# A change to a kernel

A Trainium2 kernel in Tile for eight cores. Each change is traced through the code before it is run; then its result is given, and at the end why.

## The inputs

From the reference program:

~~~python
kernel_name = 'mk_hybrid_d1_jaxref_r8_379b2b'
~~~

The reference program's inputs, by name, type and shape, before any split over the cores:

~~~text
L0_attn_a_x: bfloat16 [4, 512, 128]
L0_attn_a_Wq: bfloat16 [128, 128]
L0_attn_a_Wk: bfloat16 [128, 128]
L0_attn_a_Wv: bfloat16 [128, 128]
L0_attn_a_Wo: bfloat16 [128, 128]
L0_attn_a_bo: bfloat16 [128]
L0_attn_b_A: bfloat16 [256, 16]
L0_attn_b_Bm: bfloat16 [256, 16]
L0_attn_b_Cm: bfloat16 [16, 256]
L0_attn_b_Dv: bfloat16 [256]
L0_attn_b_W_dt: bfloat16 [256, 1]
L0_attn_b_conv_w: bfloat16 [256, 1, 3]
L0_attn_b_W_in: bfloat16 [512, 128]
L0_attn_b_W_out: bfloat16 [128, 256]
L0_ffn_Wg: bfloat16 [8, 128]
L0_ffn_bg: bfloat16 [8]
L0_ffn_bias: bfloat16 [8]
L0_ffn_W1: bfloat16 [8, 512, 128]
L0_ffn_b1: bfloat16 [8, 512]
L0_ffn_W2: bfloat16 [8, 128, 512]
L0_ffn_b2: bfloat16 [8, 128]
L0_ffn_Ws1: bfloat16 [512, 128]
L0_ffn_bs1: bfloat16 [512]
L0_ffn_Ws2: bfloat16 [128, 512]
L0_ffn_bs2: bfloat16 [128]
~~~

## The kernel

This version passes the check below.

~~~python
import ml_dtypes
import numpy as np
from concourse import bass, mybir
from concourse.kernels.custom_comms.operand import DstId, remote_transfer
from concourse.libnrt import (
    PhysicalAddress,
    get_dma_mask_from_physical,
    logical_to_physical_core_id,
)
BF = mybir.dt.bfloat16
F32 = mybir.dt.float32
AF = mybir.ActivationFunctionType
OP = mybir.AluOpType
AX = mybir.AxisListType
EPS = 1e-5
THR = 1.0
K_ID, K_NEG, K_HM, K_DM, K_N = 0, 128, 256, 272, 288
C_I0, C_I1, C_COS1, C_SIN1, C_N1 = 0, 128, 256, 768, 1280
D_COS2, D_SIN2, D_SOB, D_SPA, D_SOA, D_SPB, D_SIG, D_N2 = 0, 384, 768, 770, 772, 774, 776, 784
SLOTS = ((3, 1), (0, 1), (2, 0), (3, 2), (1, 0))
def input_shard_spec():
    return {"L0_attn_a_x": (("core_a", "core_b"), None, None)}
def build_consts():
    k = np.zeros((128, K_N), np.float32)
    k[:, K_ID : K_ID + 128] = np.eye(128)
    k[:, K_NEG : K_NEG + 128] = np.tril(np.full((128, 128), -80000.0), -1)
    for h in range(16):
        k[h * 8 : h * 8 + 8, K_HM + h] = 1
        for o in (0, 8):
            k[(64 if h < 8 else 0) + h % 8 + o, K_DM + h] = 1
    c1 = np.zeros((2, 128, C_N1), np.float32)
    c2 = np.zeros((2, 128, D_N2), np.float32)
    inv = 1.0 / 10000.0 ** (np.arange(0, 8, 2, dtype=np.float32) / 8)
    for s in range(2):
        c1[s, :, C_I0 : C_I0 + 128] = np.eye(128) * (1 - s)
        c1[s, :, C_I1 : C_I1 + 128] = np.eye(128) * s
        def table(fn, slots):
            pos = np.concatenate([SLOTS[i][s] * 128 + np.arange(128, dtype=np.float32) for i in slots])
            return fn(pos[None, :] * inv[(np.arange(128) % 8) // 2][:, None])
        c1[s, :, C_COS1 : C_COS1 + 512] = table(np.cos, (0, 1, 1, 2))
        c1[s, :, C_SIN1 : C_SIN1 + 512] = table(np.sin, (0, 1, 1, 2))
        c2[s, :, D_COS2 : D_COS2 + 384] = table(np.cos, (3, 3, 4))
        c2[s, :, D_SIN2 : D_SIN2 + 384] = table(np.sin, (3, 3, 4))
        if s == 0:
            c2[s, 0, D_SPA + 1] = 1
            c2[s, 1, D_SPB + 0] = 1
        else:
            c2[s, 1, D_SPA + 0] = 1
            c2[s, 0, D_SPB + 1] = 1
            c2[s, 0, D_SOB + 1] = 1
            c2[s, 127, D_SOA + 0] = 1
        c2[s, :, D_SIG] = s
        c2[s, :, D_SIG + 1] = 1 - s
    cv = lambda a: a.astype(ml_dtypes.bfloat16)
    return cv(k), cv(c1.reshape(256, C_N1)), cv(c2.reshape(256, D_N2))
def send_arms(tc):
    for arm in tc.SwitchCoreId([mybir.EngineType.Pool], n=512):
        rank = arm.logical % 8
        base = arm.logical - rank
        def to(r, base=base, arm=arm):
            dst = logical_to_physical_core_id(base + r, arm.node_id_4, trn_type="TRN2")
            pa = PhysicalAddress.from_phys(dst)
            src = logical_to_physical_core_id(arm.logical, arm.node_id_4, trn_type="TRN2")
            mask = get_dma_mask_from_physical(src, dst)
            return DstId(rid=pa.rid, pnc=pa.pnc), [1 << b for b in range(16) if mask >> b & 1]
        yield rank, to
def kernel(tc, ins, outs):
    nc = tc.nc
    x = ins["L0_attn_a_x"]
    out = outs[0]
    P = lambda n: ins["L0_attn_a_" + n]
    S = lambda n: ins["L0_attn_b_" + n]
    Fi = lambda n: ins["L0_ffn_" + n]
    k0, k1, k2 = build_consts()
    kc0 = nc.inline_tensor(k0, "kc0")
    kc1 = nc.inline_tensor(k1, "kc1")
    kc2 = nc.inline_tensor(k2, "kc2")
    ydr = nc.dram_tensor("ydr", [4, 512, 128], BF)
    V, A, G, T, SP = nc.vector, nc.scalar, nc.gpsimd, nc.tensor, nc.sync
    with (
        tc.manual_schedule(),
        tc.sbuf_pool(name="w", bufs=1) as wp,
        tc.sbuf_pool(name="t", bufs=2) as tp,
        tc.sbuf_pool(name="h", bufs=5) as hp,
        tc.sbuf_pool(name="p", bufs=4) as pp_,
        tc.psum_pool(name="big", bufs=2) as pbig,
        tc.psum_pool(name="sa0", bufs=1) as psa0,
        tc.psum_pool(name="sa1", bufs=1) as psa1,
        tc.psum_pool(name="sb0", bufs=1) as psb0,
        tc.psum_pool(name="sb1", bufs=1) as psb1,
    ):
        cnt = [0]
        def big():
            cnt[0] += 1
            return pbig.tile([128, 1024], F32, name=f"big{cnt[0]}", tag="big")
        turn = [0, 0]
        def sm(j, dt=F32):
            cnt[0] += 1
            skip(j)
            k = turn[j]
            return ((psa0, psa1), (psb0, psb1))[j][k].tile(
                [128, 512 if dt == F32 else 1024], dt, name=f"s{cnt[0]}", tag=f"s{j}{k}"
            )
        def skip(j):
            turn[j] = 1 - turn[j]
        def W(shape, dt, name):
            return wp.tile(shape, dt, name=name)
        def mm(o, l, r, st=True, sp=True):
            return T.matmul(o, lhsT=l, rhs=r, start=st, stop=sp, skip_group_check=True)
        xb = W([128, 4, 128], BF, "xb")
        kc = W([128, K_N], BF, "kc")
        c1 = W([128, C_N1], BF, "c1")
        c2 = W([128, D_N2], BF, "c2")
        wT = W([128, 4, 128], BF, "wT")
        W1T = W([128, 9, 512], BF, "W1T")
        W2T = W([128, 4, 9, 128], BF, "W2T")
        WinT = W([128, 512], BF, "WinT")
        w0 = W([128, 9, 512], BF, "w0")
        WoutT = W([128, 2, 128], BF, "WoutT")
        CmT = W([128, 2, 16], BF, "CmT")
        SP.dma_start(out=xb[:], in_=x[0].rearrange("(b p) d -> p b d", p=128))
        for i, n in enumerate(("Wq", "Wk", "Wv")):
            SP.dma_start_transpose(out=wT[:, i : i + 1, :], in_=P(n)[:, :])
        SP.dma_start_transpose(out=W1T[:, 8:9, :], in_=Fi("Ws1")[:, :])
        SP.dma_start_transpose(
            out=W1T[:, 0:8, :].rearrange("p e h -> p (e h)").unsqueeze(1),
            in_=Fi("W1")[:, :, :].rearrange("e h d -> (e h) d"),
        )
        SP.dma_start_transpose(out=wT[:, 3:4, :], in_=P("Wo")[:, :])
        SP.dma_start_transpose(out=W2T[:, :, 8, :], in_=Fi("Ws2")[:, :])
        for a in range(3):
            SP.dma_start(
                out=w0[:, 3 * a : 3 * a + 3, :].rearrange("p e h -> p (e h)"),
                in_=W1T[0:1, 3 * a : 3 * a + 3, :].rearrange("p e h -> p (e h)").unsqueeze(1).to_broadcast([1, 128, 1536]),
            )
        SP.dma_start_transpose(out=WinT[:].unsqueeze(1), in_=S("W_in")[:, :])
        SP.dma_start_transpose(out=WoutT[:], in_=S("W_out")[:, :])
        SP.dma_start_transpose(out=CmT[:], in_=S("Cm")[:, :])
        SP.dma_start_transpose(
            out=W2T[:, :, 0:8, :].rearrange("p a e d -> p a (e d)"),
            in_=Fi("W2")[:, :, :].rearrange("e d h -> (e d) h"),
        )
        s_ = A.partition_id() & 1
        A.dma_start(out=c1[:], in_=kc1[bass.ds(s_ * 128, 128), :])
        A.preload_act_table(AF.Exp)
        A.dma_start(out=c2[:], in_=kc2[bass.ds(s_ * 128, 128), :])
        G.dma_start(out=kc[:], in_=kc0[:, :])
        boB = W([128, 128], BF, "boB")
        G.dma_start(out=boB[:], in_=P("bo")[:].partition_broadcast(128))
        Wgn = W([8, 128], BF, "Wgn")
        G.dma_start(out=Wgn[:], in_=Fi("Wg")[:, :])
        gb = W([8, 2], BF, "gb")
        G.dma_start(out=gb[:, 0:1], in_=Fi("bg")[:].unsqueeze(1))
        G.dma_start(out=gb[:, 1:2], in_=Fi("bias")[:].unsqueeze(1))
        mhalf = W([128, 4], F32, "mhalf")
        V.memset(mhalf[:], -0.5)
        wz = W([128, 512], BF, "wz")
        V.memset(wz[:], 0.0)
        warm = sm(1)
        def keep_warm(n, to=None):
            for _ in range(n):
                mm((to or warm)[:, 0:512], wz[:, 0:128], wz[:])
        keep_warm(9)
        b2z = W([128, 128], BF, "b2z")
        V.memset(b2z[:], 0.0)
        CmZ = W([128, 2, 256], BF, "CmZ")
        V.memset(CmZ[:], 0.0)
        Va = W([128, 5, 16, 9], BF, "Va")
        V.memset(Va[:, 0:3, :, 8:9], 1.0)
        QA = W([128, 16, 256], BF, "QA")
        QB = W([128, 16, 128], BF, "QB")
        KL = W([128, 256], BF, "KL")
        KH = W([128, 2, 256], BF, "KH")
        V.memset(QA[64:128, 0:8, :], 0.0)
        V.memset(QB[64:128, 0:8, :], 0.0)
        G.memset(KL[64:128, :], 0.0)
        G.memset(KH[0:64, 1, :], 0.0)
        A.copy(out=QA[0:64, 8:16, :], in_=wz[0:64, 0:256].unsqueeze(1).to_broadcast([64, 8, 256]))
        gram = sm(1)
        for i in range(2):
            mm(gram[:, i * 128 : (i + 1) * 128], wT[:, i, :], wT[:, i, :])
        gsq = W([128, 256], BF, "gsq")
        A.activation(out=gsq[:], in_=gram[:, 0:256], func=AF.Square)
        A.copy(out=QB[0:64, 8:16, :], in_=wz[0:64, 0:128].unsqueeze(1).to_broadcast([64, 8, 128]))
        ST = {}
        def stats_tile(e, tag, nb):
            st = ST[tag] = W([128, nb, 9], F32, f"st{tag}")
            e.memset(st[:], 0.0)
            e.memset(st[:, :, 8:9], 128 * EPS)
        for tag in ("a0", "a1"):
            stats_tile(V, tag, 2)
        def stats(src, nb, tag, between=None):
            st = ST[tag]
            mv = tp.tile([128, nb, 2], F32, name=f"mv{tag}", tag=f"mv{nb}")
            rs = tp.tile([128, nb], F32, name=f"rs{tag}", tag=f"rs{nb}")
            for j in range(nb):
                V.bn_stats(out=st[:, j, 0:6], in_=src[:, j, :])
            if between:
                between()
            for j in range(nb):
                V.bn_aggr(out=mv[:, j, :], in_=st[:, j, :])
            G.tensor_tensor(out=rs[:], in0=mv[:, :, 1], in1=mhalf[:, 0:nb], op=OP.pow)
            return mv, rs
        def normed(dst, src, mv, rs, j):
            return V.tensor_scalar(
                out=dst, in0=src, scalar1=mv[:, j, 0:1], scalar2=rs[:, j : j + 1], op0=OP.subtract, op1=OP.mult
            )
        ident = kc[:, K_ID : K_ID + 128]
        lo = stats(xb[:, 0:2, :], 2, "a0")
        hi = stats(xb[:, 2:4, :], 2, "a1")
        HM = W([128, 16, 128], BF, "HM")
        G.tensor_copy(out=HM[:], in_=kc[:, K_HM : K_HM + 16].unsqueeze(2).to_broadcast([128, 16, 128]))
        AB = W([128, 2, 2, 16], BF, "AB")
        G.dma_start(out=AB[:, 0], in_=S("A")[:, :].rearrange("(a p) n -> p a n", p=128))
        G.dma_start(out=AB[:, 1], in_=S("Bm")[:, :].rearrange("(a p) n -> p a n", p=128))
        Wdt = W([128, 2, 2], BF, "Wdt")
        G.dma_start(out=Wdt[:, 0, :], in_=S("W_dt")[:, :].rearrange("(a p) o -> p (a o)", p=128))
        G.dma_start(out=Wdt[:, 1, :], in_=S("Dv")[:].rearrange("(a p) -> p a", p=128))
        cwB = W([128, 256, 3], BF, "cwB")
        G.dma_start(
            out=cwB[:].rearrange("p e k -> p (e k)"),
            in_=S("conv_w")[:, :, :].rearrange("e o k -> (e o k)").partition_broadcast(128),
        )
        DvB = W([128, 256], BF, "DvB")
        G.dma_start(out=DvB[:], in_=S("Dv")[:].partition_broadcast(128))
        Winn = W([128, 2, 128], BF, "Winn")
        G.dma_start(out=Winn[:], in_=S("W_in")[256:512, :].rearrange("(a p) d -> p a d", p=128))
        xh = W([128, 4, 128], BF, "xh")
        def norm_in(*blocks):
            for b in blocks:
                normed(xh[:, b, :], xb[:, b, :], *(lo, hi)[b // 2], b % 2)
        norm_in(0, 1)
        wR = W([128, 2, 64, 2], BF, "wR")
        wv = wT[:, 0:2, :].rearrange("p w (i two) -> p w i two", two=2)
        V.tensor_scalar(out=wR[:, :, :, 0], in0=wv[:, :, :, 1], scalar1=-1.0, scalar2=None, op0=OP.mult)
        V.tensor_copy(out=wR[:, :, :, 1], in_=wv[:, :, :, 0])
        norm_in(3, 2)
        wq, wk = wT[:, 0, :], wT[:, 1, :]
        wqr, wkr = (wR[:, i].rearrange("p i t -> p (i t)") for i in range(2))
        sg = W([128, 2], F32, "sg")
        V.tensor_copy(out=sg[:], in_=c2[:, D_SIG : D_SIG + 2])
        for i in range(2):
            V.tensor_copy(out=Va[:, 3 + i, :, 8:9], in_=sg[:, i : i + 1].unsqueeze(1).to_broadcast([128, 16, 1]))
        Fq = sm(1)
        for i in range(2):
            mm(Fq[:, i * 16 : (i + 1) * 16], gsq[:, i * 128 : (i + 1) * 128], kc[:, K_HM : K_HM + 16], i == 0, True)
        ones = W([128, 1], BF, "ones")
        V.memset(ones[:], 1.0)
        Fm = W([128, 2, 16], BF, "Fm")
        Fs = W([1, 32], F32, "Fs")
        ok = W([1, 16], F32, "ok")
        safe = W([1, 1], mybir.dt.int32, "safe")
        xs1 = big()
        xs2 = sm(0)
        for i in (1, 0, 2, 3, 4):
            o = xs1[:, i * 128 : (i + 1) * 128] if i < 3 else xs2[:, (i - 3) * 128 : (i - 2) * 128]
            b0, b1 = SLOTS[i]
            mm(o, xh[:, b0, :], c1[:, C_I0 : C_I0 + 128], True, False)
            mm(o, xh[:, b1, :], c1[:, C_I1 : C_I1 + 128], False, True)
        V.tensor_tensor(
            out=Fm[:], in0=Fq[:, 0:32].rearrange("p (i h) -> p i h", i=2),
            in1=kc[:, K_HM : K_HM + 16].unsqueeze(1).to_broadcast([128, 2, 16]), op=OP.mult,
        )
        Ft = sm(1)
        mm(Ft[0:1, 0:32], ones[:], Fm[:].rearrange("p i h -> p (i h)"))
        xT1 = W([128, 384], BF, "xT1")
        xT2 = W([128, 256], BF, "xT2")
        A.copy(out=xT1[:], in_=xs1[:, 0:384])
        V.tensor_copy(out=xT2[:], in_=xs2[:, 0:256])
        V.tensor_copy(out=Fs[:], in_=Ft[0:1, 0:32])
        V.scalar_tensor_tensor(
            out=ok[:], in0=Fs[:, 0:16], scalar=(16.0 / 70.0) ** 4, in1=Fs[:, 16:32], op0=OP.mult, op1=OP.mult
        )
        V.tensor_scalar(out=ok[:], in0=ok[:], scalar1=THR, scalar2=None, op0=OP.is_le)
        V.tensor_reduce(out=safe[:], in_=ok[:], axis=AX.X, op=OP.min)
        qk1 = W([128, 512], BF, "qk1")
        q2 = W([128, 128], BF, "q2")
        pr1, pm1, pq2 = sm(1), big(), big()
        for pp, a, b in ((pr1, wqr, wkr), (pm1, wq, wk)):
            mm(pp[:, 0:256], a, xT1[:, 0:256])
            mm(pp[:, 256:512], b, xT1[:, 128:384])
        for o, a, b in ((0, wqr, wkr), (512, wq, wk)):
            mm(pq2[:, o : o + 128], a, xT2[:, 0:128])
            mm(pq2[:, o + 128 : o + 384], b, xT2[:, 0:256])
        vp = sm(0)
        for i, xv in enumerate((xT1[:, 128:256], xT1[:, 256:384], xT2[:, 0:128], xT2[:, 128:256])):
            mm(vp[:, i * 128 : (i + 1) * 128], xv, wT[:, 2, :])
        vh = lambda i: vp[:, i * 128 : (i + 1) * 128].rearrange("p (h d) -> p h d", h=16)
        r1 = [W([128, 512], BF, f"r1{i}") for i in range(3)]
        r2 = [W([128, 384], BF, f"r2{i}") for i in range(4)]
        A.copy(out=r1[0][:], in_=pr1[:])
        V.tensor_tensor(out=r1[1][:], in0=pm1[:, 0:512], in1=c1[:, C_COS1 : C_COS1 + 512], op=OP.mult)
        safe_r = nc.values_load(
            safe[0:1, 0:1], engines=[mybir.EngineType.PE, mybir.EngineType.DVE],
            skip_runtime_bounds_check_because="only compared with zero",
        )
        V.tensor_tensor(out=r1[2][:], in0=r1[0][:], in1=c1[:, C_SIN1 : C_SIN1 + 512], op=OP.mult)
        V.tensor_tensor(out=qk1[:], in0=r1[1][:], in1=r1[2][:], op=OP.add)
        A.copy(out=r2[0][:], in_=pq2[:, 0:384])
        A.copy(out=r2[1][:], in_=pq2[:, 512:896])
        G.tensor_copy(out=KH[:, 0, :], in_=qk1[:, 256:512])
        def rope2():
            V.tensor_tensor(out=r2[2][:], in0=r2[0][:], in1=c2[:, D_SIN2 : D_SIN2 + 384], op=OP.mult)
            V.tensor_tensor(out=r2[3][:], in0=r2[1][:], in1=c2[:, D_COS2 : D_COS2 + 384], op=OP.mult)
            V.tensor_tensor(out=q2[:], in0=r2[2][:, 0:128], in1=r2[3][:, 0:128], op=OP.add)
            V.tensor_tensor(out=KL[0:64, :], in0=r2[2][0:64, 128:384], in1=r2[3][0:64, 128:384], op=OP.add)
            V.tensor_tensor(out=KH[64:128, 1, :], in0=r2[2][64:128, 128:384], in1=r2[3][64:128, 128:384], op=OP.add)
        def half(h0):
            return slice(0, 64) if h0 < 8 else slice(64, 128)
        def maskA(h0, n):
            r = half(h0)
            V.tensor_tensor(
                out=QA[r, h0 : h0 + n, :].rearrange("p h (b c) -> p h b c", b=2),
                in0=qk1[r, 0:256].rearrange("p (b c) -> p b c", b=2).unsqueeze(1).to_broadcast([64, n, 2, 128]),
                in1=HM[r, h0 : h0 + n, :].unsqueeze(2).to_broadcast([64, n, 2, 128]),
                op=OP.mult,
            )
        def maskB(h0, n):
            r = half(h0)
            V.tensor_tensor(
                out=QB[r, h0 : h0 + n, :], in0=q2[r, :].unsqueeze(1).to_broadcast([64, n, 128]),
                in1=HM[r, h0 : h0 + n, :], op=OP.mult,
            )
        keys = [
            [c[:, i * 128 : (i + 1) * 128] for c in cs for i in range(2)]
            for cs in ((qk1[:, 256:512], KL[:]), (KH[:, 0, :], KH[:, 1, :]))
        ]
        K_A, K_O2, K_B, K_O1 = range(4)
        neg = kc[:, K_NEG : K_NEG + 128]
        def softexp(sp, name):
            pT = pp_.tile([128, 8, 128], BF, name=name, tag="pT")
            A.activation(out=pT[:].rearrange("p u c -> p (u c)"), in_=sp[:], func=AF.Exp, scale=0.125)
            return pT
        def scoresA(g):
            sp = big()
            for i in range(4):
                h = 4 * g + i
                kk = keys[h // 8]
                mm(sp[:, i * 256 : i * 256 + 128], kk[K_A], QA[:, h, 128:256], True, False)
                mm(sp[:, i * 256 : i * 256 + 128], ident, neg, False, True)
                mm(sp[:, i * 256 + 128 : i * 256 + 256], kk[K_O2], QA[:, h, 0:128])
            return sp
        def valuesA(g, pT):
            for i in range(4):
                h = 4 * g + i
                mm(oA[:, :, h, :], pT[:, 2 * i + 1, :], Va[:, 3:5, h, :], g == 0 and i == 0, False)
                mm(oA[:, 0, h, :], pT[:, 2 * i, :], Va[:, 0, h, :], False, True)
        keysB = (K_A, K_B, K_O1)
        def scoresB(g):
            sp = big()
            for i in range(8):
                h, k = divmod(8 * g + i, 3)
                mm(sp[:, i * 128 : (i + 1) * 128], keys[h // 8][keysB[k]], QB[:, h, :], True, k != 1)
                if k == 1:
                    mm(sp[:, i * 128 : (i + 1) * 128], ident, neg, False, True)
            return sp
        def valuesB(g, pT):
            for i in range(8):
                h, k = divmod(8 * g + i, 3)
                mm(oB[:, h, :], pT[:, i, :], Va[:, k, h, :], g == 0 and i == 0, k == 2)
        x1 = W([128, 2, 128], F32, "x1")
        obs = W([128, 16, 9], F32, "obs")
        WgT = W([128, 8], BF, "WgT")
        Wg2 = W([8, 128], BF, "Wg2")
        gc = W([8, 1], F32, "gc")
        def gate_weights():
            V.tensor_copy(out=gc[:], in_=Wgn[:, 0:1])
            V.tensor_scalar(out=Wg2[:], in0=Wgn[:], scalar1=gc[:], scalar2=None, op0=OP.subtract)
            V.tensor_tensor(out=Wg2[:, 0:1], in0=gb[:, 0:1], in1=gb[:, 1:2], op=OP.add)
            pt = sm(0, BF)
            T.transpose(out=pt[:, 0:8], in_=Wg2[:], identity=ident[0:8, 0:8])
            V.tensor_copy(out=WgT[:], in_=pt[:, 0:8])
        A.copy(out=Va[:, 0, :, 0:8], in_=vh(0))
        for i in range(2):
            A.activation(out=Va[:, 3 + i, :, 0:8], in_=vh(1), func=AF.Copy, scale=sg[:, i : i + 1])
        A.copy(out=Va[:, 1:3, :, 0:8], in_=vp[:, 256:512].rearrange("p (b h d) -> p b h d", b=2, h=16))
        def true_max():
            MA = W([128, 256], BF, "MA")
            MB = W([128, 512], BF, "MB")
            for h in range(0, 16, 4):
                maskA(h, 4)
            rope2()
            maskB(0, 8)
            maskB(8, 8)
            pt = sm(1, BF)
            T.transpose(out=pt[:, 0:128], in_=neg, identity=ident)
            V.memset(MB[:], 0.0)
            V.tensor_copy(out=MA[:, 0:128], in_=pt[:, 0:128])
            V.tensor_copy(out=MB[:, 256:384], in_=pt[:, 0:128])
            for o, c in ((MA, 1), (MB, 0)):
                V.tensor_scalar(
                    out=o[:, 128:256], in0=sg[:, c : c + 1].to_broadcast([128, 128]), scalar1=-80000.0, scalar2=None,
                    op0=OP.mult,
                )
            bt = big()
            mx = W([128, 3, 16], F32, "mx")
            for g in range(4):
                for i in range(4):
                    o = bt[:, i * 256 : (i + 1) * 256]
                    mm(o, QA[:, 4 * g + i, 128:256], qk1[:, 256:512], True, False)
                    mm(o, ident, MA[:], False, True)
                V.tensor_reduce(
                    out=mx[:, 0, 4 * g : 4 * g + 4], in_=bt[:].rearrange("p (i c) -> p i c", i=4), axis=AX.X, op=OP.max
                )
            for g in range(8):
                for i in range(2):
                    o = bt[:, i * 512 : (i + 1) * 512]
                    q = QB[:, 2 * g + i, :]
                    mm(o[:, 0:256], q, qk1[:, 256:512], True, False)
                    mm(o[:, 256:512], q, KL[:] if g < 4 else KH[:, 1, :], False, False)
                    mm(o, ident, MB[:], False, True)
                V.tensor_reduce(
                    out=mx[:, 1, 2 * g : 2 * g + 2], in_=bt[:].rearrange("p (i c) -> p i c", i=2), axis=AX.X, op=OP.max
                )
            V.tensor_scalar(out=mx[:, 2, :], in0=mx[:, 0, :], scalar1=sg[:, 0:1], scalar2=None, op0=OP.mult)
            V.scalar_tensor_tensor(
                out=mx[:, 2, :], in0=mx[:, 1, :], scalar=sg[:, 1:2], in1=mx[:, 2, :], op0=OP.mult, op1=OP.add
            )
            MT = W([128, 3, 128], BF, "MT")
            V.memset(MT[:], 0.0)
            for c, h in ((64, 0), (0, 8)):
                V.tensor_scalar(out=MT[:, :, c : c + 8], in0=mx[:, :, h : h + 8], scalar1=-1.0, scalar2=None, op0=OP.mult)
                V.scalar_tensor_tensor(
                    out=MT[:, :, c + 8 : c + 16], in0=mx[:, :, h : h + 8], scalar=-1.0, in1=MT[:, :, c : c + 8],
                    op0=OP.mult, op1=OP.subtract,
                )
            pt = sm(1, BF)
            for i in range(3):
                T.transpose(out=pt[:, i * 128 : (i + 1) * 128], in_=MT[:, i, :], identity=ident)
            for r, h in ((slice(64, 80), slice(0, 8)), (slice(0, 16), slice(8, 16))):
                for i, o in enumerate((QA[:, :, 128:256], QB[:, :, :], QA[:, :, 0:128])):
                    V.tensor_tensor(
                        out=o[r, h, :], in0=pt[r, i * 128 : (i + 1) * 128].unsqueeze(1).to_broadcast([16, 8, 128]),
                        in1=kc[r, K_DM + h.start : K_DM + h.stop].unsqueeze(2).to_broadcast([16, 8, 128]), op=OP.mult,
                    )
            V.memset(qk1[64:80, 256:512], 1.0)
            V.memset(KL[64:80, :], 1.0)
            V.memset(KH[0:16, :, :], 1.0)
        with tc.If(safe_r == 0):
            true_max()
        maskA(0, 2)
        maskA(2, 2)
        sp_next = scoresA(0)
        maskA(4, 4)
        maskA(8, 4)
        maskA(12, 4)
        rope2()
        maskB(0, 8)
        maskB(8, 8)
        ovA = sm(0)
        oA = ovA[:, 0:288].rearrange("p (b h d) -> p b h d", b=2, h=16)
        ovB = sm(1)
        oB = ovB[:, 0:144].rearrange("p (h d) -> p h d", h=16)
        W1p = W([128, 9, 512], BF, "W1p")
        units = [(e, t) for e in range(9) for t in range(4)]
        groups = [units[i : i + 8] for i in range(0, 36, 8)]
        xt = [[W([128, 128], BF, f"xt{f}{j}") for j in range(2)] for f in range(2)]
        wr = [[W([128, 128], BF, f"wr{f}{j}") for j in range(2)] for f in range(2)]
        def frames():
            tags = ("f00", "f01", "s0", "s1", "f10", "f11")
            st = W([128, 6, 9], F32, "stn")
            G.memset(st[:], 0.0)
            G.memset(st[:, :, 8:9], 128 * EPS)
            for i, tag in enumerate(tags):
                ST[tag] = st[:, i : i + 1, :]
            for f in range(2):
                for j in range(2):
                    G.memset(xt[f][j][:, 0:1], 1.0)
                    G.memset(wr[f][j][:], 0.0)
                    G.memset(wr[f][j][:, 8:9], 1.0)
        def post_attn(j):
            rec = tp.tile([128, 16, 1], F32, name=f"rec{j}", tag="rec")
            at = tp.tile([128, 128], BF, name=f"at{j}", tag="at")
            if j == 0:
                o = oA[:, 0]
            else:
                tot = W([128, 16, 9], F32, "tot")
                V.tensor_tensor(out=tot[:], in0=oB, in1=obs[:], op=OP.add)
                o = tot[:]
            V.reciprocal(out=rec[:], in_=o[:, :, 8:9])
            V.tensor_tensor(
                out=at[:].rearrange("p (h d) -> p h d", h=16), in0=o[:, :, 0:8], in1=rec[:].to_broadcast([128, 16, 8]),
                op=OP.mult,
            )
            if j == 0:
                V.tensor_copy(out=obs[:], in_=oA[:, 1])
            yield
            pt = sm(j, BF)
            T.transpose(out=pt[:, 0:128], in_=at[:], identity=ident)
            atT = tp.tile([128, 128], BF, name=f"atT{j}", tag="atT")
            V.tensor_copy(out=atT[:], in_=pt[:, 0:128])
            yield
            po = sm(j)
            b0, b1 = SLOTS[3 if j else 1]
            mm(po[:, 0:128], c1[:, C_I0 : C_I0 + 128], xb[:, b0, :], True, False)
            mm(po[:, 0:128], c1[:, C_I1 : C_I1 + 128], xb[:, b1, :], False, False)
            mm(po[:, 0:128], atT[:], wT[:, 3, :], False, True)
            V.tensor_tensor(out=x1[:, j, :], in0=po[:, 0:128], in1=boB[:], op=OP.add)
        class FFN:
            def __init__(self, f, j, xin, xout):
                self.f, self.j, self.xin, self.xout = f, j, xin, xout
                self.tag = f"{f}{j}"
                self.hs, self.hb, self.po = {}, {}, {}
                self.side = []
            def norm(self):
                f, j = self.f, self.j
                mv, rs = stats(self.xin[:, j : j + 1, :], 1, "f" + self.tag)
                yield
                normed(xt[f][j][:, 1:128], self.xin[:, j, 1:128], mv, rs, 0)
                yield
                pt = sm(j, BF)
                T.transpose(out=pt[:, 0:128], in_=xt[f][j][:], identity=ident)
                self.xT = W([128, 128], BF, f"xT{self.tag}")
                V.tensor_copy(out=self.xT[:], in_=pt[:, 0:128])
            def logits(self):
                j = self.j
                lg = sm(j)
                mm(lg[:, 0:8], self.xT[:], WgT[:])
                self.ls = tp.tile([128, 8], F32, name=f"ls{self.tag}", tag="ls")
                self.m8 = tp.tile([128, 8], F32, name=f"m8{self.tag}", tag="m8")
                V.tensor_copy(out=self.ls[:], in_=lg[:, 0:8])
                V.max(out=self.m8[:], in_=self.ls[:])
            def gates_a(self):
                self.th = th = tp.tile([128, 8], F32, name=f"th{self.tag}", tag="th")
                A.activation(out=th[:], in_=self.ls[:], func=AF.Tanh, scale=0.5)
            def gates_parts(self):
                f, j, th = self.f, self.j, self.th
                self.wf = W([128, 8], F32, f"wf{self.tag}")
                self.sum = W([128, 128], F32, f"acc{self.tag}")
                V.tensor_scalar(out=th[:], in0=th[:], scalar1=0.5, scalar2=0.5, op0=OP.mult, op1=OP.add)
                yield
                V.scalar_tensor_tensor(
                    out=self.wf[:], in0=self.ls[:], scalar=self.m8[:, 1:2], in1=th[:], op0=OP.is_ge, op1=OP.mult
                )
                yield
                V.tensor_copy(out=wr[f][j][:, 0:8], in_=self.wf[:])
            def gates(self):
                for _ in self.gates_parts():
                    pass
            def gates_T(self):
                f, j = self.f, self.j
                pw = sm(1 - j, BF)
                T.transpose(out=pw[:, 0:128], in_=wr[f][j][:], identity=ident)
                self.wrT = W([128, 128], BF, f"wrT{self.tag}")
                V.tensor_copy(out=self.wrT[:], in_=pw[:, 0:128])
            def up(self, g):
                self.up_mm(g)
                self.up_act(g)
            def up_mm(self, g, lo=0, hi=8):
                hb = self.hb[g] = big()
                for i, (e, t) in enumerate(groups[g]):
                    if lo <= i < hi:
                        mm(hb[:, i * 128 : (i + 1) * 128], W1p[:, e, t * 128 : (t + 1) * 128], self.xT[:])
            def up_act(self, g, lo=0, hi=8):
                hi, hb = min(hi, len(groups[g])), self.hb[g]
                if lo == 0:
                    self.ht = hp.tile([128, 8, 128], BF, name=f"h{self.tag}{g}", tag="h")
                ht = self.ht
                A.activation(
                    out=ht[:, lo:hi, :].rearrange("p i c -> p (i c)"), in_=hb[:, lo * 128 : hi * 128], func=AF.Gelu
                )
                for i in range(lo, hi):
                    self.hs[groups[g][i]] = ht[:, i, :]
            def mm(self, g, swap=False, apart=False):
                po = sm(self.j ^ swap)
                self.po[g] = [po[:, 0:128], (big() if apart else po)[:, 128:256]]
                es = [e for e, t in groups[g] if t == 3]
                for i, e in enumerate(es):
                    for t in range(4):
                        mm(self.po[g][i], self.hs[e, t], W2T[:, t, e, :], t == 0 and (apart or not i), t == 3 and e != 8)
                if 8 in es:
                    mm(po[:, 0:128], self.wrT[:], b2z[:], False, not self.side)
                    for s in self.side:
                        mm(po[:, 0:128], ident, s[:], False, s is self.side[-1])
            def acc_side(self, g):
                po = self.po[g]
                for i, e in enumerate([e for e, t in groups[g] if t == 3]):
                    s = W([128, 128], BF, f"sd{self.tag}{e}")
                    A.activation(
                        out=s[:], in_=po[i], func=AF.Copy, scale=self.wf[:, e : e + 1]
                    )
                    self.side.append(s)
            def acc(self, g, only=None):
                j, po = self.j, self.po[g]
                for i, e in enumerate([e for e, t in groups[g] if t == 3]):
                    if only not in (None, i):
                        continue
                    o, w = po[i], self.wf[:, e : e + 1] if e < 8 else None
                    if e == 8:
                        V.tensor_tensor(out=self.xout[:, j, :], in0=o, in1=self.sum[:], op=OP.add)
                    elif e == 1 and j == 0:
                        self.odd = W([128, 128], F32, f"odd{self.tag}")
                        V.tensor_scalar(out=self.odd[:], in0=o, scalar1=w, scalar2=None, op0=OP.mult)
                    else:
                        s = self.odd if e % 2 and j == 0 else self.sum
                        V.scalar_tensor_tensor(
                            out=s[:], in0=o, scalar=w, in1=s[:] if e else self.xin[:, j, :], op0=OP.mult, op1=OP.add
                        )
            def fold(self):
                V.tensor_tensor(out=self.sum[:], in0=self.sum[:], in1=self.odd[:], op=OP.add)
        x2 = W([128, 2, 128], F32, "x2")
        x3 = W([128, 2, 128], F32, "x3")
        x4 = W([128, 2, 128], BF, "x4")
        f1 = [FFN(0, j, x1, x2) for j in range(2)]
        f2 = [FFN(1, j, x3, x4) for j in range(2)]
        def weights1():
            for a in range(9):
                V.tensor_tensor(out=W1p[:, a, :], in0=W1T[:, a, :], in1=w0[:, a, :], op=OP.subtract)
                if a in (2, 4, 6, 7):
                    b = {2: 0, 4: 3, 6: 5, 7: 7}[a]
                    G.dma_start(
                        out=W1p[0:1, b : a + 1, :].rearrange("p e h -> p (e h)"),
                        in_=Fi("b1")[b : a + 1, :].rearrange("e h -> (e h)").unsqueeze(0),
                    )
                elif a == 8:
                    G.dma_start(out=W1p[0:1, 8, :], in_=Fi("bs1")[:].unsqueeze(0))
                yield
        def chain(*gens):
            for g in gens:
                if callable(g):
                    g()
                    yield
                else:
                    yield from g
                    yield
        Wc = W([128, 4, 256], BF, "Wc")
        WoH = W([128, 2, 128], BF, "WoH")
        wm = W([128, 1], F32, "wm")
        Wa = W([128, 128], BF, "Wa")
        Wgm = W([128, 128], BF, "Wgm")
        M1 = W([128, 128], BF, "M1")
        CmO = W([128, 128], BF, "CmO")
        zt = W([128, 2, 128], BF, "zt")
        zT = W([128, 2, 130], BF, "zT")
        stt = W([64, 2, 128], F32, "stt")
        mt = [W([128, 128], BF, f"mt{j}") for j in range(2)]
        EDG = [W([128, 128], BF, f"edg{j}") for j in range(2)]
        SPt = [W([64, 4], F32, f"spt{j}") for j in range(2)]
        su = [W([64, 128], F32, f"su{j}") for j in range(2)]
        ini = W([64, 2], F32, "ini")
        car = W([64, 2], F32, "car")
        wmR = W([128, 128], BF, "wmR")
        def weights2():
            WdR = W([128, 2, 128], BF, "WdR")
            WdB = W([128, 2, 16], BF, "WdB")
            DvW = W([128, 2, 128], BF, "DvW")
            G.tensor_copy(out=WdR[:], in_=Wdt[:, 0, :].unsqueeze(2).to_broadcast([128, 2, 128]))
            G.tensor_tensor(
                out=WdB[:], in0=AB[:, 1, :, :], in1=Wdt[:, 0, :].unsqueeze(2).to_broadcast([128, 2, 16]), op=OP.mult
            )
            yield
            G.tensor_tensor(
                out=DvW[:], in0=Winn[:], in1=Wdt[:, 1, :].unsqueeze(2).to_broadcast([128, 2, 128]), op=OP.mult
            )
            G.memset(Wa[:], 0.0)
            G.memset(Wgm[:], 0.0)
            G.memset(CmO[:], 0.0)
            G.memset(zT[:], 0.0)
            yield
            for j in range(2):
                G.memset(mt[j][:], 0.0)
                G.memset(EDG[j][:], 0.0)
                G.memset(SPt[j][:], 0.0)
                G.memset(su[j][:], 0.0)
            G.memset(SPt[0][0:16, 1:2], 1.0)
            G.memset(car[:], 0.0)
            G.memset(car[0:16, :], 1.0)
            G.memset(ini[:], 0.0)
            G.memset(ini[32:48, 1:2], 1.0)
            G.tensor_copy(out=ini[32:48, 0:1], in_=sg[32:48, 0:1])
            yield
            V.tensor_reduce(out=wm[:], in_=WinT[:, 256:512], axis=AX.X, op=OP.add)
            V.tensor_scalar(out=wm[:], in0=wm[:], scalar1=1.0 / 256, scalar2=None, op0=OP.mult)
            yield
            pw = sm(0)
            for a in range(2):
                mm(pw[:, 0:16], WdR[:, a, :], AB[:, 0, a, :], a == 0, a == 1)
            for a in range(2):
                mm(pw[:, 16:32], Winn[:, a, :], WdB[:, a, :], False, a == 1)
            for a in range(2):
                mm(pw[:, 128:256], DvW[:, a, :], WoutT[:, a, :], False, a == 1)
            for a in range(2):
                mm(pw[0:16, 256:384], CmT[:, a, :], WoutT[:, a, :], False, a == 1)
            yield
            V.tensor_copy(out=Wgm[:, 0:16], in_=pw[:, 16:32])
            V.tensor_scalar(
                out=Wa[:, 0:64].rearrange("p (k n) -> p k n", k=2)[:, :, 0:16],
                in0=pw[:, 0:16].unsqueeze(1).to_broadcast([128, 2, 16]), scalar1=wm[:], scalar2=None, op0=OP.mult,
            )
            yield
            A.copy(out=M1[:], in_=pw[:, 128:256])
            for r in (0, 32):
                A.copy(out=CmO[r : r + 16, :], in_=pw[0:16, 256:384])
            yield
            G.tensor_copy(out=wmR[:], in_=wm[:].to_broadcast([128, 128]))
            for k in range(3):
                G.tensor_tensor(out=Wc[:, k, :], in0=WinT[:, 0:256], in1=cwB[:, :, k], op=OP.mult)
            G.tensor_tensor(out=Wc[:, 3, :], in0=WinT[:, 256:512], in1=DvB[:], op=OP.mult)
            G.tensor_tensor(out=Wc[:, 1, :], in0=Wc[:, 1, :], in1=Wc[:, 3, :], op=OP.subtract)
            G.tensor_copy(out=CmZ[32:48, 0, :], in_=CmZ[0:16, 0, :])
            G.tensor_scalar(out=CmZ[0:64, 1, :], in0=CmZ[0:64, 0, :], scalar1=-1.0, scalar2=None, op0=OP.mult)
            G.tensor_scalar(out=WoH[:], in0=WoutT[:], scalar1=0.5, scalar2=None, op0=OP.mult)
        steps = [("A", g) for g in range(4)] + [("B", g) for g in range(6)]
        scores = lambda t: (scoresA if t[0] == "A" else scoresB)(t[1])
        side = chain(post_attn(0), f1[0].norm())
        wgen = weights1()
        def late_loads():
            yield
            yield
            G.dma_start(out=b2z[0:8, :], in_=Fi("b2")[:, :])
            G.dma_start(out=b2z[8:9, :], in_=Fi("bs2")[:].unsqueeze(0))
            G.dma_start(out=CmZ[0:16, 0, :], in_=S("Cm")[:, :])
        lw = late_loads()
        SP.dma_start(
            out=ydr[:, :, :].rearrange("b (p c) d -> p b (c d)", p=128),
            in_=wz[:].unsqueeze(1).to_broadcast([128, 4, 512]),
        )
        w2 = weights2()
        vals = lambda t, p: (valuesA if t[0] == "A" else valuesB)(t[1], p)
        prev = None
        for i, (blk, g) in enumerate(steps):
            pT = softexp(sp_next, f"pT{i}")
            if i + 1 < len(steps):
                sp_next = scores(steps[i + 1])
            if i == 1:
                frames()
            if i == 3:
                gate_weights()
            if prev:
                vals(*prev)
            prev = ((blk, g), pT)
            for _ in range({4: 1, 5: 1, 6: 2}.get(i, 0)):
                next(side, None)
            for _ in range({3: 4, 5: 2, 6: 3}.get(i, 0)):
                next(wgen, None)
            next(lw, None)
            if i in (2, 3, 4):
                next(w2, None)
            if i == 8:
                for _ in side:
                    pass
                a_ = f1[0]
                next(w2, None)
        A.preload_act_table(AF.Gelu)
        vals(*prev)
        a_.up(0)
        for _ in wgen:
            pass
        zc = [zT[:, j, 1:129] for j in range(2)]
        def ssm_pre(j, ap=None, between=None):
            mv, rs = stats(x2[:, j : j + 1, :], 1, f"s{j}", between)
            yield
            normed(zt[:, j, :], x2[:, j, :], mv, rs, 0)
            yield
            pt = sm(j, BF)
            T.transpose(out=pt[:, 0:128], in_=zt[:, j, :], identity=ident)
            V.tensor_copy(out=zc[j], in_=pt[:, 0:128])
            yield
            ap = (ap or sm)(j)
            mm(ap[:, 0:128], Wa[:], zc[j])
            mm(ap[:, 128:256], wmR[:], zc[j])
            mm(ap[:, 256:384], Wgm[:], zc[j])
            dts = tp.tile([16, 128], F32, name=f"dts{j}", tag="dts")
            A.copy(out=dts[:], in_=ap[0:16, 128:256])
            yield
            V.tensor_tensor(out=su[j][0:16, :], in0=ap[0:16, 256:384], in1=dts[:], op=OP.mult)
            yield
            V.tensor_tensor_scan(
                out=stt[:, j, :], data0=ap[0:64, 0:128], data1=su[j][:], initial=ini[:, j : j + 1], op0=OP.mult, op1=OP.add
            )
        def exchange(cc, j):
            for rank, to in send_arms(tc):
                d, e = to(rank ^ 1)
                me, f = to(rank)
                par = rank & 1
                sem = cc.sems[j].sem
                tr = [
                    remote_transfer(dst_ids=[d], dma_engine_mask=e[i], remote_sem=sem, src=src, dst=dst)
                    for i, (src, dst) in enumerate(
                        [(zt[0:1, j, :], EDG[j][0:1, :]), (zt[127:128, j, :], EDG[j][1:2, :])]
                    )
                ]
                so = 2 * par if j == 0 else 2 * (1 - par)
                for i, t in enumerate((d, me)):
                    m = [q for q in (e, f)[i] if q > e[1]][4 * i : 4 * i + 4]
                    for k, r in enumerate((32, 0)):
                        tr.append(
                            remote_transfer(
                                dst_ids=[t], dma_engine_mask=sum(m[2 * k : 2 * k + 2]), remote_sem=sem,
                                src=stt[r : r + 16, j, 127:128], dst=SPt[j][32:48, so + k : so + k + 1],
                            )
                        )
                cc.remote_dma_fused(tr)
            cc.wait_inc(cc.sems[j], 10, acquire=[EDG[j][:], SPt[j][:]])
        cr = W([64, 4], F32, "cr")
        def carries():
            r = slice(32, 48)
            s0, s1 = sg[r, 0:1], sg[r, 1:2]
            c1_, P1, E1, P2, E2 = (SPt[0][r, 1:2], SPt[0][r, 2:3], SPt[0][r, 3:4], SPt[1][r, 0:1], SPt[1][r, 1:2])
            V.tensor_scalar(
                out=mt[0][0:64, :], in0=stt[:, 0, :], scalar1=SPt[0][:, 1:2], scalar2=None, op0=OP.mult
            )
            V.scalar_tensor_tensor(out=cr[r, 0:1], in0=c1_, scalar=P1, in1=E1, op0=OP.mult, op1=OP.add)
            V.tensor_scalar(out=cr[r, 2:3], in0=cr[r, 0:1], scalar1=s0, scalar2=None, op0=OP.mult)
            yield
            V.scalar_tensor_tensor(out=cr[r, 1:2], in0=cr[r, 0:1], scalar=P2, in1=E2, op0=OP.mult, op1=OP.add)
            V.scalar_tensor_tensor(out=car[r, 1:2], in0=cr[r, 1:2], scalar=s1, in1=cr[r, 2:3], op0=OP.mult, op1=OP.add)
            V.tensor_scalar(out=mt[1][0:64, :], in0=stt[:, 1, :], scalar1=car[:, 1:2], scalar2=None, op0=OP.mult)
        def ssm_main(j, D):
            y = sm(0)[:, 0:256]
            for e in range(2):
                es = slice(e * 128, (e + 1) * 128)
                mm(y[:, es], Wc[:, 3, es], zc[j], e == 0, False)
                mm(D[:, es], Wc[:, 0, es], zT[:, j, 0:128], e == 0, False)
                mm(D[:, es], Wc[:, 1, es], zc[j], False, False)
                mm(D[:, es], Wc[:, 2, es], zT[:, j, 2:130], False, False)
            return y
        def ssm_states(j, y, D):
            for k, t in ((0, y), (1, D)):
                for e in range(2):
                    es = slice(e * 128, (e + 1) * 128)
                    mm(t[:, es], CmZ[:, k, es], mt[j][:], False, not k)
        def ssm_post(j, y, D):
            po = sm(j)
            hp_, o = po[:, 128:130], po[:, 0:128]
            def halos():
                so, sp_ = (D_SOB, D_SPA) if j == 0 else (D_SOA, D_SPB)
                mm(hp_, zt[:, 1 - j, :], c2[:, so : so + 2], False, False)
                mm(hp_, EDG[j][:], c2[:, sp_ : sp_ + 2], False, True)
            def copy():
                hl = tp.tile([128, 2], BF, name=f"hl{j}", tag="hl")
                V.tensor_copy(out=hl[:], in_=hp_)
                return hl
            mm(o, zc[j], ident, True, False)
            mm(o, zc[j], M1[:], False, False)
            if j:
                halos()
                yield
                hl = copy()
            ssm_states(j, y, D)
            th = tp.tile([128, 256], F32, name=f"tg{j}", tag="tg")
            A.activation(out=th[:], in_=y, func=AF.Tanh, scale=0.5)
            t = tp.tile([128, 256], BF, name=f"tz{j}", tag="tz")
            if not j:
                mm(o, mt[0][:], CmO[:], False, False)
                yield
                halos()
                hl = copy()
                yield
            for e in range(2):
                es = slice(e * 128, (e + 1) * 128)
                mm(D[:, e * 128 : e * 128 + 1], Wc[:, 0, es], hl[:, 0:1], False, False)
                mm(D[:, e * 128 + 127 : e * 128 + 128], Wc[:, 2, es], hl[:, 1:2], False, e == 1)
            V.scalar_tensor_tensor(out=t[:], in0=th[:], scalar=1.0, in1=D, op0=OP.add, op1=OP.mult)
            yield
            if j:
                mm(o, mt[1][:], CmO[:], False, False)
            yield
            for e in range(2):
                mm(o, t[:, e * 128 : (e + 1) * 128], WoH[:, e, :], False, e == 1)
            V.tensor_tensor(out=x3[:, j, :], in0=o, in1=x2[:, j, :], op=OP.add)
        def run(gen):
            for _ in gen:
                pass
        a_, b_ = f1
        side = chain(post_attn(1), f1[1].norm())
        next(side)
        a_.up(1)
        a_.logits()
        a_.gates_a()
        next(w2)
        next(side)
        next(w2)
        next(side)
        next(w2)
        next(side)
        a_.gates()
        a_.up(2)
        a_.up(3)
        a_.mm(0)
        a_.mm(1)
        a_.up(4)
        next(side)
        a_.acc(0, 0)
        next(side)
        a_.acc(0, 1)
        a_.mm(2, True)
        a_.acc(1)
        b_.up(0)
        b_.logits()
        a_.acc(2)
        b_.up_mm(1)
        b_.gates_a()
        b_.up_act(1)
        skip(1)
        a_.gates_T()
        a_.mm(3)
        a_.mm(4)
        b_.up(2)
        bg = b_.gates_parts()
        a_.acc(3)
        next(bg)
        a_.fold()
        next(bg)
        a_.acc(4)
        run(bg)
        run(w2)
        shared = [EDG[0][:], EDG[1][:], SPt[0][:], SPt[1][:], ydr[:, :, :]]
        with tc.collective(replica_groups=[list(range(8))], shared_outs=shared, sems=4) as cc:
            wide = []
            def wide_ap(j):
                wide.append(big())
                return wide[0]
            side = ssm_pre(0, wide_ap)
            next(side)
            b_.up(3)
            b_.mm(0)
            b_.acc(0)
            b_.up(4)
            b_.mm(1)
            b_.acc_side(1)
            next(side)
            b_.gates_T()
            b_.mm(2, True)
            b_.acc_side(2)
            next(side)
            b_.mm(3, apart=True)
            b_.acc(3)
            next(side)
            b_.mm(4)
            next(side)
            b_.acc(4)
            run(side)
            exchange(cc, 0)
            sB = ssm_pre(1)
            next(sB)
            wb = big()
            DA = wb[:, 512:768]
            yA = ssm_main(0, DA)
            keep_warm(5, wb)
            cg = carries()
            next(cg)
            post = ssm_post(0, yA, DA)
            next(post)
            next(sB)
            next(post)
            next(sB)
            next(post)
            next(sB)
            next(post)
            next(sB)
            run(post)
            n0 = f2[0].norm()
            next(n0)
            run(sB)
            exchange(cc, 1)
            next(n0)
            a_, b_ = f2
            DB = sm(1)[:, 0:256]
            yB = ssm_main(1, DB)
            keep_warm(3, big())
            run(n0)
            a_.up_mm(0)
            post = ssm_post(1, yB, DB)
            next(post)
            def send(j):
                for rank, to in send_arms(tc):
                    d, e = to(0)
                    b, s = divmod(rank, 2)
                    blk = 3 - s if j else s
                    cc.remote_dma_fused(
                        [
                            remote_transfer(
                                dst_ids=[d], dma_engine_mask=sum(e[:8]), remote_sem=cc.sems[2 + j].sem,
                                src=x4[:, j, :], dst=ydr[b, blk * 128 : blk * 128 + 128, :],
                            )
                        ]
                    )
                    if rank == 0:
                        cc.wait_inc(cc.sems[2 + j], 64, acquire=[ydr[:, :, :]])
                SP.dma_start(out=out[:, j * 256 : j * 256 + 256, :], in_=ydr[:, j * 256 : j * 256 + 256, :])
            run(cg)
            next(post)
            a_.up_act(0)
            a_.up(1)
            next(post)
            a_.up(2)
            a_.logits()
            a_.gates_a()
            run(post)
            n1 = b_.norm()
            next(n1)
            a_.gates()
            a_.mm(0)
            a_.up(3)
            a_.mm(1)
            next(n1)
            a_.up(4)
            a_.mm(2, True)
            run(n1)
            a_.acc(0)
            a_.acc(1)
            b_.up(0)
            skip(1)
            b_.logits()
            b_.up_mm(1)
            b_.up_act(1)
            b_.gates_a()
            a_.mm(3)
            a_.acc(2)
            skip(1)
            a_.gates_T()
            b_.up(2)
            a_.mm(4)
            bg = b_.gates_parts()
            a_.acc(3)
            next(bg)
            a_.fold()
            next(bg)
            a_.acc(4)
            send(0)
            run(bg)
            b_.up(3)
            b_.mm(0)
            b_.acc(0)
            b_.up(4)
            b_.gates_T()
            b_.mm(1)
            b_.acc_side(1)
            b_.mm(2, True)
            b_.acc_side(2)
            b_.mm(3, apart=True)
            b_.acc(3)
            b_.mm(4, True)
            b_.acc(4)
            send(1)
~~~

## The check

Each version is built for the chip and then run in the instruction-level simulator with its race detector on. The run must end, and the outputs must be finite and agree with the reference within bounds. A version can fail by a data race, a semaphore race, a deadlock, NaN or inf, wrong values, a read of memory that it has not written, or a refusal by the build. The simulator fills memory that was never written with NaN and refuses most reads of bytes that still belong to an earlier tile. Tile gives a tile its slot at its first write; tiles of one tag take their slots in the order in which the code first writes them, while other ready work may be reordered; a deadlock over slots is found when the kernel is built. The race detector takes semaphore waits and drains, with what follows from them, as order. Queue order serves between TensorE's matmuls and transposes, except in the row-tile case below; on another engine it does not order a compute instruction's write after an earlier compute instruction's read, whatever the distance. It also counts as data races, when nothing orders them, two engines on one PSUM bank and 32-partition quadrant, reads included; two matmuls from different row tiles of one tiling mode into one bank and quadrant; and two Pool instructions in which different Q7 cores both read or both write the same 16 partitions, the cores being counted from each operand's start partition. A wait on an engine's compute instruction covers its earlier compute instructions. Most reads of SBUF or PSUM bytes last written under another tensor's name are refused, padding included.

## Change 1, to the kernel above

~~~diff
--- before.py
+++ after.py
@@ -800,6 +800,7 @@
             V.tensor_scalar(
                 out=mt[0][0:64, :], in0=stt[:, 0, :], scalar1=SPt[0][:, 1:2], scalar2=None, op0=OP.mult
             )
+            yield
             V.scalar_tensor_tensor(out=cr[r, 0:1], in0=c1_, scalar=P1, in1=E1, op0=OP.mult, op1=OP.add)
             V.tensor_scalar(out=cr[r, 2:3], in0=cr[r, 0:1], scalar1=s0, scalar2=None, op0=OP.mult)
             yield
@@ -943,6 +944,7 @@
             post = ssm_post(0, yA, DA)
             next(post)
             next(sB)
+            next(cg)
             next(post)
             next(sB)
             next(post)
@@ -984,24 +986,23 @@
             a_.up_act(0)
             a_.up(1)
             next(post)
-            a_.up(2)
+            run(post)
             a_.logits()
-            a_.gates_a()
-            run(post)
             n1 = b_.norm()
             next(n1)
+            a_.gates_a()
+            a_.up(2)
             a_.gates()
             a_.mm(0)
             a_.up(3)
+            next(n1)
             a_.mm(1)
-            next(n1)
+            run(n1)
             a_.up(4)
             a_.mm(2, True)
-            run(n1)
             a_.acc(0)
             a_.acc(1)
             b_.up(0)
-            skip(1)
             b_.logits()
             b_.up_mm(1)
             b_.up_act(1)
~~~

### Trace

1. The diff, in order.
 - Hunk 1: a `yield` in `carries()` after the `mt[0]` write. It touches `mt[0]`, `cr` and `SPt[0]`.
 - Hunk 2: an added `next(cg)` after the first `next(post); next(sB)`.
 - Hunk 3: `run(post)` moves ahead of `a_.logits()`; `a_.gates_a()` and `a_.up(2)` go after the first `next(n1)`; `run(n1)` goes before `a_.up(4)` and `a_.mm(2, True)`; one `skip(1)` is dropped. It touches tags `s00/s01`, `s10/s11`, `big`, `h`, and the `t` pool.

2. Does the generator still stop in the right places? The first `next(cg)` writes `mt[0][0:64, :]`. `next(post)` then runs `ssm_states(0, ...)` and `mm(o, mt[0][:], CmO[:], ...)`, both after that write. The second `next(cg)` writes `cr[r, 0:1]` and `cr[r, 2:3]` and halts at the old yield. `run(cg)` then does `cr[r, 1:2]`, `car` and `mt[1]`. No stage is skipped or run twice.

3. Could a moved `cr` operation read `SPt` too early? It reads only `SPt[0]` columns 1 to 3, acquired by `cc.wait_inc(cc.sems[0], 10, acquire=[EDG[0][:], SPt[0][:]])`. The reads of `SPt[1]` (`P2`, `E2`) stay in `run(cg)`, after `exchange(cc, 1)`. The second exchange writes `SPt[1]`, not `SPt[0]`. Operands and partitions 32 to 47 are unchanged.

4. Does `ssm_post(1)` still see `mt[1]`? `run(cg)` precedes its second `next(post)`, which does the halo copy, the states, the tanh and `t`. The third step does `mm(o, mt[1][:], CmO[:], ...)`; `run(post)` does the `WoH` products and writes `x3[:, 1, :]`. `n1 = b_.norm()` comes after that, so its `bn_stats` has its source written.

5. Tag s1 by hand; call the slot of `DB` X and the other Y. `DB`=X and `po` of `ssm_post(1)`=Y.
 Before: `a_.mm(2, True)`=X, n1's `pt`=Y, `skip` leaves the turn at Y, `b_.logits`=Y.
 After: n1's `pt`=X, `a_.mm(2, True)`=Y, `b_.logits`=X with no skip.
 Is each predecessor finished? `DB` is last read by the `t` operation in the second step of post. `po` is last read by the `x3` add in `run(post)`. `pt` is read by the copy to `xT11` before `lg` is written. The dropped `skip` exactly offsets the swap, so `lg` does not land on the still-unread `mm(2)` result.

6. Continue to the end of s1. The remaining `skip(1)` takes the turn from Y to X, so `a_.gates_T` puts `pw`=X, over `lg`, already copied to `ls`. `b_.mm(0)`=Y, over `mm(2)`, whose `a_.acc(2)` is printed earlier. `b_.mm(1)`=X, over `pw`, after the copy to `wrT`. `b_.mm(3, apart=True)`=Y, after `b_.acc(0)`. No old tile is used after its successor's first write.

7. Tag s0: call n0's `pt` slot Q and `yB`'s slot R. `lg`=R, and `yB`'s tanh read is already issued. `a_.mm(0)`=Q, `a_.mm(1)`=R after the copy of `lg`, `mm(3)`=Q after `acc(0)`, `mm(4)`=R after `acc(1)`. The order of allocations is as before.

8. `big` has two slots. `up(2)` moves, but the sequence stays hb0, hb1, hb2, hb3, hb4, and each is read by its own `up_act` before the tile two later is written. The five `h` slots: `b_.up(0)` reuses h0 after `a_.mm(0)`, and `b_.up_act(1)` reuses h1 after `a_.mm(1)`. Groups of eight units hold whole experts, so `mm(g)` needs only its own tile.

9. `t` pool: n1's `mv`/`rs` take the slots of sB, whose `normed` is long issued. `th` of f10 is written by `gates_a` before `gates()` reads it; `ls` and `m8` were filled in `logits`.

10. Accumulation bits: could the swapped banks leave stale state? `mm(2)`'s first matmul in Y has start set, and its second expert's columns follow with start off. The Trainium skill's PSUM page says a first-flag matmul clears the whole bank's bits in the quadrants it writes, so those columns overwrite. `lg` in X starts afresh too.

11. Cross-engine order: all moved work depends only on lines printed above it, on every engine, so no cycle forms. Pool keeps its order: `exchange`, then n1's pow, then `send`. The moved Tanh sits between Gelu calls, as it would in either order. The read-after-write pairs go through named tiles that Tile tracks.

12. Weighing: the riskiest access is `b_.logits` with the `skip(1)` gone. It is closed by n1's `pt` now taking X ahead of `mm(2)`, which puts `lg` over a consumed tile. No fault was found; the forecast is a pass.

Verdict before the run: it passes the check (chance of passing: 94 in 100).

### Result

The version passed the check.

## Why change 1 passed

A near version deadlocked:

~~~text
concourse.bass_interp.DeadlockException: Deadlock detected!
Tile s82_2386 (needed by I-2387, InstMatmult from kernel.py::109) is waiting for a slot of tag 's11' of pool 'sb1' (bufs=1); all of that tag's slots are held by s80_2361.
If the tiles on a line above must be live at the same time, raise bufs= for their tag or give some of them another tag.
Core 0, ins I-2390, InstTensorCopy from kernel.py::521 deadlocked waiting for instruction I-2387, InstMatmult from kernel.py::109 to complete in instruction I-2390
Core 0, ins I-2391, InstMax from kernel.py::522 deadlocked waiting for instruction I-2390, InstTensorCopy from kernel.py::521 to complete in instruction I-2391
[cut]
~~~

From that version to this one:

~~~diff
--- before.py
+++ after.py
@@ -1004,5 +1004,4 @@
             a_.acc(1)
             b_.up(0)
-            skip(1)
             b_.logits()
             b_.up_mm(1)
~~~

It holds because the `s1` turns still alternate so that `b_.logits()` lands on a consumed tile. Both `sm` and `skip` flip `turn[j]`. After `DB` and the `po` of `ssm_post(1)`, `run(n1)` now puts its `pt` over `DB`, and `a_.mm(2, True)` takes the other slot, over `po`. With `skip(1)` gone before `b_.logits()`, `lg` takes the slot of `pt`, already copied to `xT11`.

The near version differs only by keeping that `skip(1)`. It flips once more, so `lg` falls on the slot of `a_.mm(2, True)`. The message agrees: an `InstTensorCopy` waits for the matmul into `s82_2386` and an `InstMax` waits for that copy, which fits `lg` in `logits`, and `s80_2361` holds `s11`. Counting tiles back from `lg`, with one `big` for `b_.up(0)`, makes s80 the `po` of `a_.mm(2, True)`.

That tile is read by `a_.acc(2)`, printed after `b_.logits()`. Under `manual_schedule`, the vector copy of `lg` stands ahead of `a_.acc(2)`. The copy waits for the matmul, the matmul for the slot, and the slot for `a_.acc(2)`, the held tile's only reader, behind the copy. The message names the first two links; the last is read from the code. The deciding rule, one buffer per tag held until its last reader, comes from the code and the message.

The trace in hindsight. The forecast was right. Step 5 decided it: `pt` on the `DB` slot, `a_.mm(2, True)` on the other, `lg` back on the first, and the dropped `skip` offsetting the swap. Recounted through `sm` and `skip`, those slots are correct, and the near version's s80 and s82 confirm that keeping the line makes `lg` collide with `mm(2)`. Steps 6 and 7 also recount: `gates_T` over `lg`, `b_.mm(0)` after `a_.acc(2)`, and the `s0` order unchanged. Step 11's "no cycle forms" covers data dependences; slot cycles are closed by steps 5 to 9. The pass settles the doubts over the `cr` split and the moved `run(n1)` for the simulator only; nothing was run on a chip.

To carry over. When a reorder moves a tile allocation between alternating one-buffer tags, replay the turns, including every bare `skip`, and check that each new tile's slot was last read by an instruction printed earlier on the reading engine.
